# Rework of the routed-row and count matmuls inside the attention tiles, plus added waits at the first query step and in the expert output scatter

A Trainium2 kernel in raw Bass, reviewed for correctness before it was run.

## The reference

~~~python
import numpy as np
import jax
import jax.numpy as jnp
def _softmax(x, axis=-1):
    return jax.nn.softmax(x, axis=axis)
def _gelu(x):
    return jax.nn.gelu(x, approximate=True)
def _silu(x):
    return jax.nn.silu(x)
def _sigmoid(x):
    return jax.nn.sigmoid(x)
def _layernorm(x, axis=-1, eps=1e-05):
    m = jnp.mean(x, axis=axis, keepdims=True)
    v = jnp.var(x, axis=axis, keepdims=True)
    return (x - m) / jnp.sqrt(v + eps)
def _scatter_add(tgt, idx, src, axis=0):
    return tgt.at[idx].add(src)
def _segment_sum(src, seg, n):
    return jax.ops.segment_sum(src, seg, n)
kernel_name = 'mk_adaln_d1_jaxref_r8_2d4b5d'
def setup_inputs(seed: int=0):
    np.random.seed(seed)
    _w = jnp.asarray
    def _L0_attn_setup():
        import jax, jax.numpy as jnp
        import numpy as np
        B, S, H = (4, 256, 256)
        key = jax.random.key(seed)
        k1, k2, k3 = jax.random.split(key, 3)
        xav_qkv = float(np.sqrt(6.0 / (H + 3 * H)))
        xav_out = float(np.sqrt(6.0 / (H + H)))
        return {'hidden_states': jax.random.normal(k1, (B, S, H), dtype=jnp.float32), 'w_qkv': jax.random.uniform(k2, (3 * H, H), minval=-xav_qkv, maxval=xav_qkv, dtype=jnp.float32), 'b_qkv': jnp.zeros((3 * H,), dtype=jnp.float32), 'w_out': jax.random.uniform(k3, (H, H), minval=-xav_out, maxval=xav_out, dtype=jnp.float32), 'b_out': jnp.zeros((H,), dtype=jnp.float32)}
    _L0_attn_in = _L0_attn_setup()
    def _L0_ffn_setup():
        import jax, jax.numpy as jnp
        import numpy as np
        COST_LAMBDA = 1e-07
        HID = [128, 256, 384, 512, 128, 256, 384, 512]
        TOP_K = 2
        def _gelu(v):
            return jax.nn.gelu(v, approximate=False)
        def _forward(x, down_w, down_b, up_w, up_b, router_w, router_b, shared_w1, shared_b1, shared_w2, shared_b2, core_w, core_b, expert_params):
            E = len(expert_params)
            h = x @ down_w + down_b
            cost = jnp.array([w1.shape[0] * w1.shape[1] + w2.shape[0] * w2.shape[1] for w1, _, w2, _ in expert_params], jnp.float32)
            logits = x @ router_w + router_b - COST_LAMBDA * cost
            probs = jax.nn.softmax(logits, axis=-1)
            topv, topi = jax.lax.top_k(probs, TOP_K)
            gate = jax.nn.softmax(topv, axis=-1)
            out = jnp.zeros_like(h)
            for k in range(TOP_K):
                mask = jax.nn.one_hot(topi[..., k], E, dtype=h.dtype)
                acc = jnp.zeros_like(h)
                for e, (w1, b1, w2, b2) in enumerate(expert_params):
                    hm = h * mask[..., e:e + 1]
                    acc = acc + (_gelu(_gelu(hm) @ w1 + b1) @ w2 + b2)
                out = out + acc * gate[..., k:k + 1]
            out = out + 0.1 * (_gelu(_gelu(h) @ shared_w1 + shared_b1) @ shared_w2 + shared_b2)
            out = out @ up_w + up_b
            out = out + (_gelu(x) @ core_w + core_b)
            return out
        key = jax.random.key(seed)
        ks = iter(jax.random.split(key, 80))
        def W(shape):
            return jax.random.normal(next(ks), shape, jnp.float32) * 0.02
        B, T, D, L = (4, 256, 256, 128)
        inp = {'x': jax.random.normal(next(ks), (B, T, D), jnp.float32)}
        inp['down_w'] = W((D, L))
        inp['down_b'] = jnp.zeros((L,), jnp.float32)
        inp['up_w'] = W((L, D))
        inp['up_b'] = jnp.zeros((D,), jnp.float32)
        inp['router_w'] = W((D, len(HID)))
        inp['router_b'] = jnp.zeros((len(HID),), jnp.float32)
        inp['shared_w1'] = W((L, L))
        inp['shared_b1'] = jnp.zeros((L,), jnp.float32)
        inp['shared_w2'] = W((L, L))
        inp['shared_b2'] = jnp.zeros((L,), jnp.float32)
        inp['core_w'] = W((D, D))
        inp['core_b'] = jnp.zeros((D,), jnp.float32)
        for e, h in enumerate(HID):
            inp[f'e{e}_w1'] = W((L, h))
            inp[f'e{e}_b1'] = jnp.zeros((h,), jnp.float32)
            inp[f'e{e}_w2'] = W((h, L))
            inp[f'e{e}_b2'] = jnp.zeros((L,), jnp.float32)
        return inp
    _L0_ffn_in = _L0_ffn_setup()
    _L0_c = _w((lambda *s: np.random.randn(*s).astype(np.float32) * 0.05)(4, 256))
    _L0_wmod = _w((lambda *s: np.random.randn(*s).astype(np.float32) * 0.05)(256, 6 * 256) * 256 ** (-0.5))
    _d = {'L0_attn_hidden_states': _L0_attn_in['hidden_states'], 'L0_attn_w_qkv': _L0_attn_in['w_qkv'], 'L0_attn_b_qkv': _L0_attn_in['b_qkv'], 'L0_attn_w_out': _L0_attn_in['w_out'], 'L0_attn_b_out': _L0_attn_in['b_out'], 'L0_ffn_down_w': _L0_ffn_in['down_w'], 'L0_ffn_down_b': _L0_ffn_in['down_b'], 'L0_ffn_up_w': _L0_ffn_in['up_w'], 'L0_ffn_up_b': _L0_ffn_in['up_b'], 'L0_ffn_router_w': _L0_ffn_in['router_w'], 'L0_ffn_router_b': _L0_ffn_in['router_b'], 'L0_ffn_shared_w1': _L0_ffn_in['shared_w1'], 'L0_ffn_shared_b1': _L0_ffn_in['shared_b1'], 'L0_ffn_shared_w2': _L0_ffn_in['shared_w2'], 'L0_ffn_shared_b2': _L0_ffn_in['shared_b2'], 'L0_ffn_core_w': _L0_ffn_in['core_w'], 'L0_ffn_core_b': _L0_ffn_in['core_b'], 'L0_ffn_e0_w1': _L0_ffn_in['e0_w1'], 'L0_ffn_e0_b1': _L0_ffn_in['e0_b1'], 'L0_ffn_e0_w2': _L0_ffn_in['e0_w2'], 'L0_ffn_e0_b2': _L0_ffn_in['e0_b2'], 'L0_ffn_e1_w1': _L0_ffn_in['e1_w1'], 'L0_ffn_e1_b1': _L0_ffn_in['e1_b1'], 'L0_ffn_e1_w2': _L0_ffn_in['e1_w2'], 'L0_ffn_e1_b2': _L0_ffn_in['e1_b2'], 'L0_ffn_e2_w1': _L0_ffn_in['e2_w1'], 'L0_ffn_e2_b1': _L0_ffn_in['e2_b1'], 'L0_ffn_e2_w2': _L0_ffn_in['e2_w2'], 'L0_ffn_e2_b2': _L0_ffn_in['e2_b2'], 'L0_ffn_e3_w1': _L0_ffn_in['e3_w1'], 'L0_ffn_e3_b1': _L0_ffn_in['e3_b1'], 'L0_ffn_e3_w2': _L0_ffn_in['e3_w2'], 'L0_ffn_e3_b2': _L0_ffn_in['e3_b2'], 'L0_ffn_e4_w1': _L0_ffn_in['e4_w1'], 'L0_ffn_e4_b1': _L0_ffn_in['e4_b1'], 'L0_ffn_e4_w2': _L0_ffn_in['e4_w2'], 'L0_ffn_e4_b2': _L0_ffn_in['e4_b2'], 'L0_ffn_e5_w1': _L0_ffn_in['e5_w1'], 'L0_ffn_e5_b1': _L0_ffn_in['e5_b1'], 'L0_ffn_e5_w2': _L0_ffn_in['e5_w2'], 'L0_ffn_e5_b2': _L0_ffn_in['e5_b2'], 'L0_ffn_e6_w1': _L0_ffn_in['e6_w1'], 'L0_ffn_e6_b1': _L0_ffn_in['e6_b1'], 'L0_ffn_e6_w2': _L0_ffn_in['e6_w2'], 'L0_ffn_e6_b2': _L0_ffn_in['e6_b2'], 'L0_ffn_e7_w1': _L0_ffn_in['e7_w1'], 'L0_ffn_e7_b1': _L0_ffn_in['e7_b1'], 'L0_ffn_e7_w2': _L0_ffn_in['e7_w2'], 'L0_ffn_e7_b2': _L0_ffn_in['e7_b2'], 'L0_c': _L0_c, 'L0_wmod': _L0_wmod}
    _x0 = _d['L0_attn_hidden_states']
    _d['L0_attn_hidden_states'] = jax.random.normal(jax.random.fold_in(jax.random.key(seed), 1), (4, 1024, 256), dtype=_x0.dtype)
    del _x0
    return _d
def reference(L0_attn_hidden_states, L0_attn_w_qkv, L0_attn_b_qkv, L0_attn_w_out, L0_attn_b_out, L0_ffn_down_w, L0_ffn_down_b, L0_ffn_up_w, L0_ffn_up_b, L0_ffn_router_w, L0_ffn_router_b, L0_ffn_shared_w1, L0_ffn_shared_b1, L0_ffn_shared_w2, L0_ffn_shared_b2, L0_ffn_core_w, L0_ffn_core_b, L0_ffn_e0_w1, L0_ffn_e0_b1, L0_ffn_e0_w2, L0_ffn_e0_b2, L0_ffn_e1_w1, L0_ffn_e1_b1, L0_ffn_e1_w2, L0_ffn_e1_b2, L0_ffn_e2_w1, L0_ffn_e2_b1, L0_ffn_e2_w2, L0_ffn_e2_b2, L0_ffn_e3_w1, L0_ffn_e3_b1, L0_ffn_e3_w2, L0_ffn_e3_b2, L0_ffn_e4_w1, L0_ffn_e4_b1, L0_ffn_e4_w2, L0_ffn_e4_b2, L0_ffn_e5_w1, L0_ffn_e5_b1, L0_ffn_e5_w2, L0_ffn_e5_b2, L0_ffn_e6_w1, L0_ffn_e6_b1, L0_ffn_e6_w2, L0_ffn_e6_b2, L0_ffn_e7_w1, L0_ffn_e7_b1, L0_ffn_e7_w2, L0_ffn_e7_b2, L0_c, L0_wmod):
    def _L0_attn_ref(hidden_states, w_qkv, b_qkv, w_out, b_out):
        import jax, jax.numpy as jnp
        import numpy as np
        B, S, H = (4, 256, 256)
        Bc, Sc, Hc = hidden_states.shape
        scaling = jnp.sqrt(jnp.asarray(Hc, hidden_states.dtype))
        qkv = jnp.einsum('bsh,oh->bso', hidden_states, w_qkv) + b_qkv
        q, k, v = jnp.split(qkv, 3, axis=-1)
        scores = jnp.einsum('bqh,bkh->bqk', q, k) / scaling
        probs = jax.nn.softmax(scores, axis=-1)
        context = jnp.einsum('bqk,bkh->bqh', probs, v)
        out = jnp.einsum('bsh,oh->bso', context, w_out) + b_out
        return out
    def _L0_ffn_ref(x, down_w, down_b, up_w, up_b, router_w, router_b, shared_w1, shared_b1, shared_w2, shared_b2, core_w, core_b, e0_w1, e0_b1, e0_w2, e0_b2, e1_w1, e1_b1, e1_w2, e1_b2, e2_w1, e2_b1, e2_w2, e2_b2, e3_w1, e3_b1, e3_w2, e3_b2, e4_w1, e4_b1, e4_w2, e4_b2, e5_w1, e5_b1, e5_w2, e5_b2, e6_w1, e6_b1, e6_w2, e6_b2, e7_w1, e7_b1, e7_w2, e7_b2):
        import jax, jax.numpy as jnp
        import numpy as np
        COST_LAMBDA = 1e-07
        HID = [128, 256, 384, 512, 128, 256, 384, 512]
        TOP_K = 2
        def _gelu(v):
            return jax.nn.gelu(v, approximate=False)
        def _forward(x, down_w, down_b, up_w, up_b, router_w, router_b, shared_w1, shared_b1, shared_w2, shared_b2, core_w, core_b, expert_params):
            E = len(expert_params)
            h = x @ down_w + down_b
            cost = jnp.array([w1.shape[0] * w1.shape[1] + w2.shape[0] * w2.shape[1] for w1, _, w2, _ in expert_params], jnp.float32)
            logits = x @ router_w + router_b - COST_LAMBDA * cost
            probs = jax.nn.softmax(logits, axis=-1)
            topv, topi = jax.lax.top_k(probs, TOP_K)
            gate = jax.nn.softmax(topv, axis=-1)
            out = jnp.zeros_like(h)
            for k in range(TOP_K):
                mask = jax.nn.one_hot(topi[..., k], E, dtype=h.dtype)
                acc = jnp.zeros_like(h)
                for e, (w1, b1, w2, b2) in enumerate(expert_params):
                    hm = h * mask[..., e:e + 1]
                    acc = acc + (_gelu(_gelu(hm) @ w1 + b1) @ w2 + b2)
                out = out + acc * gate[..., k:k + 1]
            out = out + 0.1 * (_gelu(_gelu(h) @ shared_w1 + shared_b1) @ shared_w2 + shared_b2)
            out = out @ up_w + up_b
            out = out + (_gelu(x) @ core_w + core_b)
            return out
        ep = [(e0_w1, e0_b1, e0_w2, e0_b2), (e1_w1, e1_b1, e1_w2, e1_b2), (e2_w1, e2_b1, e2_w2, e2_b2), (e3_w1, e3_b1, e3_w2, e3_b2), (e4_w1, e4_b1, e4_w2, e4_b2), (e5_w1, e5_b1, e5_w2, e5_b2), (e6_w1, e6_b1, e6_w2, e6_b2), (e7_w1, e7_b1, e7_w2, e7_b2)]
        return _forward(x, down_w, down_b, up_w, up_b, router_w, router_b, shared_w1, shared_b1, shared_w2, shared_b2, core_w, core_b, ep)
    x = L0_attn_hidden_states
    mod = (_silu(L0_c) @ L0_wmod).reshape(L0_c.shape[0], 6, 1, -1)
    sa, ca, ga, sb, cb, gb = (mod[:, 0], mod[:, 1], mod[:, 2], mod[:, 3], mod[:, 4], mod[:, 5])
    ga = (2 * (ga >= 0) - 1) * jnp.maximum(jnp.abs(ga), 0.25)
    gb = (2 * (gb >= 0) - 1) * jnp.maximum(jnp.abs(gb), 0.25)
    h = _layernorm(x, axis=-1) * (1 + ca) + sa
    x = x + ga * _L0_attn_ref(h, L0_attn_w_qkv, L0_attn_b_qkv, L0_attn_w_out, L0_attn_b_out)
    h = _layernorm(x, axis=-1) * (1 + cb) + sb
    x = x + gb * _L0_ffn_ref(h, L0_ffn_down_w, L0_ffn_down_b, L0_ffn_up_w, L0_ffn_up_b, L0_ffn_router_w, L0_ffn_router_b, L0_ffn_shared_w1, L0_ffn_shared_b1, L0_ffn_shared_w2, L0_ffn_shared_b2, L0_ffn_core_w, L0_ffn_core_b, L0_ffn_e0_w1, L0_ffn_e0_b1, L0_ffn_e0_w2, L0_ffn_e0_b2, L0_ffn_e1_w1, L0_ffn_e1_b1, L0_ffn_e1_w2, L0_ffn_e1_b2, L0_ffn_e2_w1, L0_ffn_e2_b1, L0_ffn_e2_w2, L0_ffn_e2_b2, L0_ffn_e3_w1, L0_ffn_e3_b1, L0_ffn_e3_w2, L0_ffn_e3_b2, L0_ffn_e4_w1, L0_ffn_e4_b1, L0_ffn_e4_w2, L0_ffn_e4_b2, L0_ffn_e5_w1, L0_ffn_e5_b1, L0_ffn_e5_w2, L0_ffn_e5_b2, L0_ffn_e6_w1, L0_ffn_e6_b1, L0_ffn_e6_w2, L0_ffn_e6_b2, L0_ffn_e7_w1, L0_ffn_e7_b1, L0_ffn_e7_w2, L0_ffn_e7_b2)
    return x
_drawn_inputs = setup_inputs
def setup_inputs(seed=0):
    import zlib
    import numpy as np
    out = dict(_drawn_inputs(seed))
    spreads = {'L0_attn_b_qkv': (0.0, 0.333),
     'L0_attn_b_out': (0.0, 0.339),
     'L0_ffn_down_b': (0.0, 0.8),
     'L0_ffn_up_b': (0.0, 0.334),
     'L0_ffn_router_b': (0.0, 0.8),
     'L0_ffn_shared_b1': (0.0, 0.8),
     'L0_ffn_shared_b2': (0.0, 0.8),
     'L0_ffn_core_b': (0.0, 0.308),
     'L0_ffn_e0_b1': (0.0, 0.8),
     'L0_ffn_e0_b2': (0.0, 0.8),
     'L0_ffn_e1_b1': (0.0, 0.8),
     'L0_ffn_e1_b2': (0.0, 0.8),
     'L0_ffn_e2_b1': (0.0, 0.8),
     'L0_ffn_e2_b2': (0.0, 0.8),
     'L0_ffn_e3_b1': (0.0, 0.8),
     'L0_ffn_e3_b2': (0.0, 0.8),
     'L0_ffn_e4_b1': (0.0, 0.8),
     'L0_ffn_e4_b2': (0.0, 0.8),
     'L0_ffn_e5_b1': (0.0, 0.8),
     'L0_ffn_e5_b2': (0.0, 0.8),
     'L0_ffn_e6_b1': (0.0, 0.8),
     'L0_ffn_e6_b2': (0.0, 0.8),
     'L0_ffn_e7_b1': (0.0, 0.8),
     'L0_ffn_e7_b2': (0.0, 0.8)}
    factors = {'L0_attn_w_qkv': 2.668,
     'L0_ffn_down_w': 8.0,
     'L0_ffn_up_w': 3.468,
     'L0_ffn_router_w': 8.0,
     'L0_ffn_shared_w1': 8.0,
     'L0_ffn_shared_w2': 8.0,
     'L0_ffn_e0_w1': 8.0,
     'L0_ffn_e0_w2': 8.0,
     'L0_ffn_e1_w1': 8.0,
     'L0_ffn_e1_w2': 8.0,
     'L0_ffn_e2_w1': 8.0,
     'L0_ffn_e2_w2': 8.0,
     'L0_ffn_e3_w1': 8.0,
     'L0_ffn_e3_w2': 8.0,
     'L0_ffn_e4_w1': 8.0,
     'L0_ffn_e4_w2': 8.0,
     'L0_ffn_e5_w1': 8.0,
     'L0_ffn_e5_w2': 8.0,
     'L0_ffn_e6_w1': 8.0,
     'L0_ffn_e6_w2': 8.0,
     'L0_ffn_e7_w1': 8.0,
     'L0_ffn_e7_w2': 8.0}
    for name, (base, spread) in spreads.items():
        noise = np.random.default_rng([zlib.crc32(name.encode()), seed]).standard_normal(out[name].shape)
        drawn = base * np.exp(spread * noise) if base else spread * noise
        out[name] = jnp.asarray(drawn.astype(out[name].dtype))
    for name, factor in factors.items():
        out[name] = (out[name] * factor).astype(out[name].dtype)
    return out
~~~

## The kernel before

This version failed with a data race:

~~~text
RaceCondition: Single-core race (core 0)
WRITE(ql) without proper synchronization with prior op READ(grow) that updates rows_stored to 16, but this WRITE only waited on rows_stored >= 0. The prior op is SDMA packets on HWDGE queue of SP (qSPDynamicHW) engines 0,1,2,3 (#7 on engine 0).
Prior Instruction I-60 :  SP DMACopy wait:S[grow_made]>=1 out=[dt.float32@rows_dram_set:[[1024, 4], [1, 1024]]] in=[dt.float32@grow_set:[[1024, 4], [1, 1024]]] queue=qSPDynamicHW mode=Copy oob_is_err=True cce_op=AluOpType.bypass single_packet=False ant_dge_precooked=True  update:S[rows_stored]+=16
Current Instruction I-1110 : DVE TensorScalarPtr wait:S[qh_ready]>=1 out=[dt.float32r@ql_set:[[2048, 128], [1, 512]]] in=[dt.float32@sc_set:[[2048, 128], [1, 512]], dt.float32@bqk_set:[[2, 128], [1, 1]], dt.float32@qh_set:[[2048, 128], [1, 512]]] op0=AluOpType.add reverse0=False op1=AluOpType.subtract reverse1=False apply_transpose=False is_tensor_scalar_addr=False is_scalar_tensor_tensor=True is_tensor_tensor_scan=False negate_second_output=False  update:S[ql_ready]++1
~~~

Parts that the change does not touch are left out, as marked.

~~~python
import concourse.bass as bass
from concourse import mybir
from contextlib import ExitStack
B, S, D, L = 4, 1024, 256, 128
P = 128
DC = D // P
TB = S // P
CH = 512
HB = S // CH
NCH = B * HB
TC = CH // P
HID = [128, 256, 384, 512, 128, 256, 384, 512]
E = len(HID)
LN_EPS = 1e-5
COST_LAMBDA = 1e-7
SCORE_SCALE = 1.0 / 16.0
assert SCORE_SCALE * SCORE_SCALE * D == 1.0
UNITS = [(0, 0)] + [(e + 1, j) for e, h in enumerate(HID) for j in range(h // P)]
NU = len(UNITS)
LAST_UNIT = {g: max(u for u, (gg, _) in enumerate(UNITS) if gg == g) for g in range(E + 1)}
FIRST_UNIT = {g: min(u for u, (gg, _) in enumerate(UNITS) if gg == g) for g in range(E + 1)}
GROUPS = E + 1
QU = max(h // P for h in HID)
TT = 512
JT = TT // P
REGION = B * S
NTILES = 2 * B * S // TT + E - 1
DUMMY = E * REGION
ROW = P + 4
GATE, IDX = P, P + 1
YROWS = 2 * B * S
# ... lines 32 to 35 left out
ALU = mybir.AluOpType
ACT = mybir.ActivationFunctionType
AX = mybir.AxisListType.X
# ... lines 39 to 54 left out
class Piece:
    def __init__(self, src, shape, turn=False, scale=1.0, hi=None, lo=None, expert=None, batch=None, dst=None):
        self.src, self.shape, self.turn, self.scale = src, shape, turn, scale
        self.hi, self.lo, self.expert, self.batch, self.dst = hi, lo, expert, batch, dst
# ... lines 59 to 61 left out
def adaln_block(nc, a, out):
    ctx = ExitStack()
    attn = ExitStack()
    K = Kept()
    K.hf_dram = nc.dram_tensor("hf_dram", (NCH, P, DC, CH), fp32, kind="Internal").ap()
    K.rows_dram = nc.dram_tensor("rows_dram", (B, 4, D), fp32, kind="Internal").ap()
    K.region = nc.dram_tensor("region", (DUMMY + TT, ROW), fp32, kind="Internal").ap()
    K.wexp = nc.dram_tensor("wexp", (E, P, 2, 2, QU * P), fp32, kind="Internal").ap()
    K.cg_dram = nc.dram_tensor("cg_dram", (B, P, 2, DC * D), fp32, kind="Internal").ap()
    K.ug_dram = nc.dram_tensor("ug_dram", (B, P, 2, D), fp32, kind="Internal").ap()
    K.y_dram = nc.dram_tensor("y_dram", (YROWS + TT, P), fp32, kind="Internal").ap()
    with ctx, attn:
        def keep(name, shape, dt=fp32, c=ctx):
            return c.enter_context(nc.sbuf_tensor(name, shape, dt))
        K.sems = lambda *names: [ctx.enter_context(nc.semaphore(n)) for n in names]
# ... lines 77 to 143 left out
def aggregate(v, dc, n, lo, hi, sem):
    for t in range(lo, hi):
        last = v.bn_aggr(n.mv[:, t, :], n.stat[:, t, :])
    dc.link(last)
    v.tensor_scalar(n.ve[:, lo:hi], n.mv[:, lo:hi, 1], LN_EPS, None, ALU.add).then_inc(sem, 1)
def root_and_shift(g, pc, n, lo, hi, halfneg, sem):
    g.tensor_scalar(n.nmr[:, lo:hi], n.mv[:, lo:hi, 0], -1.0, 0.0, ALU.mult, ALU.add)
    pc.link(g.tensor_tensor(n.rstd[:, lo:hi], n.ve[:, lo:hi], halfneg[:, lo:hi], ALU.pow))
    g.tensor_tensor(n.nmr[:, lo:hi], n.nmr[:, lo:hi], n.rstd[:, lo:hi], ALU.mult).then_inc(sem, 1)
def normalise(nc, n, dst, t, src, sem):
    nc.scalar.activation(dst, src, ACT.Identity, scale=n.rstd[:, t:t + 1], bias=n.nmr[:, t:t + 1]).then_inc(sem, 1)
def route(v, dve, dc, K, f, part):
    every = [P, TB, E]
    tiles = slice(f * TB, (f + 1) * TB)
    if part == 0:
        dve.wait_ge(K.lt_read, f + 2)
        dc.link(v.tensor_tensor(K.lo8, K.lt[:, :, 0:E], K.lt[:, :, E:2 * E], ALU.add))
        dc.link(v.tensor_tensor(K.lo8, K.lo8, K.rb_bc[:].unsqueeze(1).to_broadcast(every), ALU.add))
# ... lines 162 to 172 left out
        dc.link(last)
        v.tensor_tensor(K.mm[:, 0:TB, :], K.k01[:, :, 0, :], K.k01[:, :, 1, :], ALU.add).then_inc(K.mm_ready, 1)
    elif part == 1:
        dve.wait_ge(K.e_ready, f * 2 + 1)
# ... lines 177 to 180 left out
    else:
# ... lines 182 to 184 left out
        v.tensor_copy(K.pay[:, tiles, 0, GATE], K.g0[:])
        v.tensor_tensor(K.pay[:, tiles, 1, GATE], K.g1[:], K.g0[:], ALU.mult).then_inc(K.gates_ready, 1)
def place_rows(v, dve, dc, K, f, cnt):
    dve.wait_ge(K.cnt_ps, f + 1)
    dc.link(v.tensor_tensor(K.off[:], cnt[:, 0:TB, :], K.base[:].unsqueeze(1).to_broadcast([P, TB, E]), ALU.add))
# ... lines 190 to 193 left out
    dc.link(v.reduce_sum(K.posf[:], K.m01[:], AX))
    v.tensor_copy(K.pos[:, f], K.posf[:]).then_inc(K.pos_ready, 1)
def route_exp(nc, act, K, f, part):
    dst, src = ((K.e8, K.d8), (K.g1, K.dp))[part]
    act.wait_ge(K.d_ready, f * 2 + part + 1)
    nc.scalar.activation(dst[:], src[:], ACT.Exp).then_inc(K.e_ready, 1)
def count_rows(nc, pe, K, f, cnt):
    pe.wait_ge(K.mm_ready, f + 1)
    flat, dst = K.mm[:].rearrange("p t e -> p (t e)"), cnt.rearrange("p t e -> p (t e)")
# ... lines 203 to 206 left out
def scatter(nc, pool, K, f, lo, hi):
    if lo == 0:
        pool.wait_ge(K.pos_ready, f + 1)
        pool.wait_ge(K.gates_ready, f + 1)
        pool.wait_ge(K.filled[f], 16 * E if f else 16 * (E + 1))
    for n in range(lo, hi):
        t, k = n // 2, n % 2
        if n % TB == 0:
            pool.wait_ge(K.pay_ready, 2 * f + n // TB + 1)
        nc.gpsimd.indirect_dma_start(K.region, bass.IndirectOffsetOnAxis(ap=K.pos[:, f, t, k:k + 1], axis=0),
                                     K.pay[:, f * TB + t, k, :], None).then_inc(K.scattered, 16)
def prepare(nc, a, K):
    setup = ExitStack()
    with setup:
        def sbt(name, shape, dt=fp32):
            return setup.enter_context(nc.sbuf_tensor(name, shape, dt))
# ... lines 223 to 242 left out
        bank = [setup.enter_context(nc.psum_tensor(f"bank{k}", [P, 512], fp32)) for k in range(8)]
# ... lines 244 to 249 left out
        with nc.Block() as block:
            @block.sync
            def _(sp):
# ... lines 253 to 260 left out
                sp.wait_ge(grow_made, 1)
                sp.dma_start(K.rows_dram, grow[:]).then_inc(K.rows_stored, 16)
            @block.gpsimd
            def _(pool):
# ... lines 265 to 381 left out
            def _(pe):
                mm = nc.tensor.matmul
                def pair(dst, lhs, rhs):
                    for o in range(DC):
                        last = mm(dst, lhs(o), rhs(o), start=(o == 0), stop=(o == DC - 1))
# ... lines 387 to 403 left out
                for k in range(DC):
                    pair(bank[4 + k][:, 0:D], lambda o: wqkv[:, 2 * DC + o, k * P:(k + 1) * P],
                         lambda o: woT[:, o, :]).then_inc(fold_ps, 1)
                def columns(dst, segs, sem):
                    for w, seg in enumerate(segs):
                        for k in range(DC):
# ... lines 410 to 430 left out
def attention(nc, a, K, attn):
    def sbt(name, shape, dt=fp32):
        return attn.enter_context(nc.sbuf_tensor(name, shape, dt))
# ... lines 434 to 460 left out
    wtmp = sbt("wtmp", [P, L])
    zrow = sbt("zrow", [P, JT, ROW])
    zeros = sbt("zeros", [P, P])
    psc = ExitStack()
    sc = psc.enter_context(nc.psum_tensor("sc", [P, 2, S], fp32))
    ptp = psc.enter_context(nc.psum_tensor("ptp", [P, S], fp32))
    ob = [psc.enter_context(nc.psum_tensor(f"ob{k}", [P, 512], fp32)) for k in range(2)]
    quad = [sc[:, n // 2, (n % 2) * CH:(n % 2 + 1) * CH] for n in range(4)]
    lg_bank = (quad[0], ptp[:, 0:512])
    c_cols = ptp[:, CH:CH + 2 * E]
    c_once = c_cols.rearrange("p (e two) -> p e two", two=2)[:, :, 0]
    vbank = [ptp[:, 0:512], ptp[:, 512:1024], ob[0][:], ob[1][:]]
    spare = [ob[n][:, D:2 * D] for n in range(2)]
    cnt = spare[0][:, 0:(TB + 1) * E].rearrange("p (t e) -> p t e", e=E)
    w_in = K.sems("w_in0", "w_in1")
    w_stored = (K.w_stored0, K.w_stored1)
    turned_halves = [(pTh[:, n * TC:(n + 1) * TC, :].rearrange("p t q -> p (t q)"),
                      pTl[:, n * TC:(n + 1) * TC, :].rearrange("p t q -> p (t q)"),
                      ptp[:, n * CH:(n + 1) * CH]) for n in range(2)]
    (ga_in, gv_in, d_s, p_s, w_taken, w_split, z_made, fvar_ready, fshift_ready, xhatF_ready, turned,
     fturned, keys_ready, hff_ready, ht_ready, f_ready, q_ps, qh_ready, ql_ready, v_ps, vh_ready, vl_ready,
     sc_ready, negm_ready, p_ready, pt_ready, pth_ready, ptl_ready, pv_ready, xp_ready, x1_ready,
     lg_ps, lg_ready, lt_ready, cur_ready, rows_ps, rows_made, c_ps) = K.sems(
        "ga_in", "gv_in", "d_s", "p_s", "w_taken", "w_split", "z_made", "fvar_ready", "fshift_ready",
        "xhatF_ready", "turned", "fturned", "keys_ready", "hff_ready", "ht_ready", "f_ready", "q_ps",
        "qh_ready", "ql_ready", "v_ps", "vh_ready", "vl_ready", "sc_ready", "negm_ready", "p_ready",
        "pt_ready", "pth_ready", "ptl_ready", "pv_ready", "xp_ready", "x1_ready", "lg_ps",
        "lg_ready", "lt_ready", "cur_ready", "rows_ps", "rows_made", "c_ps")
    xvar_ready, xshift_ready, xhat_ready, lt_read = (
        K.xvar_ready, K.xshift_ready, K.xhat_ready, K.lt_read)
    one = lambda w: w.rearrange("p (n l) -> p n l", n=1)
    cols = lambda n, k: K.wexp[n, :, k, :, :]
    pieces = [Piece(a["down_w"].rearrange("(c p) l -> p c l", p=P), (DC, L), hi=drow[:, :, 0, :], lo=drow[:, :, 1, :])]
    for e in range(E):
        n = HID[e] // P
        pieces.append(Piece(a[f"e{e}_w1"].rearrange("l (q n) -> l q n", n=n), (P, n), turn=True, dst=K.wexp[e, :, 0, :, 0:n * P]))
        pieces.append(Piece(a[f"e{e}_w2"].rearrange("(p n) l -> p n l", n=n), (n, L), expert=e, dst=K.wexp[e, :, 1, :, 0:n * L]))
    pieces.append(Piece(one(a["shared_w1"]), (1, P), hi=K.sw1[:, 0:1, :], lo=K.sw1[:, 1:2, :]))
    pieces.append(Piece(one(a["shared_w2"]), (1, L), scale=0.1, hi=K.sw2[:, 0:1, :], lo=K.sw2[:, 1:2, :]))
    for b in range(B):
        pieces.append(Piece(a["core_w"].rearrange("(c p) n -> p c n", p=P), (DC, D), batch=b, dst=K.cg_dram[b]))
        pieces.append(Piece(one(a["up_w"]), (1, D), batch=b, dst=K.ug_dram[b]))
    out_of = [k for k, piece in enumerate(pieces) if piece.dst is not None]
    FIRST_PIECES = 11
    PER_BATCH = -(-(len(pieces) - FIRST_PIECES) // (B - 1))
    share = lambda b: range(0 if b == 0 else FIRST_PIECES + (b - 1) * PER_BATCH,
                            min(len(pieces), FIRST_PIECES + b * PER_BATCH))
    def staged(k):
        s0, s1 = pieces[k].shape
        return stage[:, k % 2, 0:s0 * s1].rearrange("p (x y) -> p x y", x=s0)
    SPARE = [("rows", 0), ("rows", 1), ("rows", 2), ("rows", 3), ("count", None), ("rows", 4), ("rows", 5), ("rows", 6),
             ("rows", 7)]
    def row(t):
        return x_all[:, t, :]
    with nc.Block() as block:
        @block.sync
        def _(sp):
            sp.wait_ge(K.rows_stored, 16)
            sp.dma_start(gv_bc[:], K.rows_dram[:, 3, :].partition_broadcast(P)).then_inc(gv_in, 16)
            sp.dma_start(ga_bc[:], K.rows_dram[:, 0, :].partition_broadcast(P)).then_inc(ga_in, 16)
            def load(k):
                if k >= 2:
                    sp.wait_ge(w_taken, k - 1)
                sp.dma_start(staged(k), pieces[k].src).then_inc(w_in[k % 2], 16)
                if pieces[k].batch is not None:
                    sp.dma_start(grow[:, k % 2, :], K.rows_dram[pieces[k].batch, 1, :].partition_broadcast(P)).then_inc(w_in[k % 2], 16)
            def store(k):
                if pieces[k].dst is not None:
                    n = out_of.index(k)
                    wide = pieces[k].dst.shape[-1]
                    sp.wait_ge(w_split, n + 1)
                    sp.dma_start(pieces[k].dst, wst[:, n % 2, :, 0:wide].bitcast(fp32)).then_inc(w_stored[n % 2], 16)
            def fill(q):
                for e in range(E):
# ... lines 535 to 557 left out
        def _(pool):
            g = nc.gpsimd
            pc = Chain(pool, p_s)
            def split_piece(k):
# ... lines 562 to 591 left out
                pool.sem_inc(w_taken, 1)
            def inverse_root(n, lo, hi, seen, count, made):
                pool.wait_ge(seen, count)
                root_and_shift(g, pc, n, lo, hi, K.halfneg, made)
            pc.link(g.memset(zeros[:], 0.0))
            pc.link(g.memset(zrow[:], 0.0))
            g.iota(zrow[:, :, IDX].bitcast(u32), pattern=[[1, JT]], base=YROWS, channel_multiplier=JT).then_inc(z_made, 1)
            pool.wait_ge(K.a0_made, 1)
            for e in range(E):
# ... lines 601 to 621 left out
        def _(dve):
# ... lines 623 to 632 left out
            def split_ffn(f, half):
                cols = slice(half * CH, (half + 1) * CH)
                for c in range(DC):
                    dve.wait_ge(hff_ready, f * 4 + 2 * half + c + 1)
                    dc.link(v.tensor_copy(fh[:, c, cols], hff[:, c, :]))
                    v.tensor_tensor(fl[:, c, cols], hff[:, c, :], fh[:, c, cols].bitcast(fp32), ALU.subtract).then_inc(f_ready, 1)
            def row_max(b, t):
                dve.wait_ge(sc_ready, b * TB + t + 1)
                dc.link(v.reduce_max(mx[:, t:t + 1], sc[:, t % 2, :], AX))
                v.tensor_scalar(negm[:, t:t + 1], mx[:, t:t + 1], -SCORE_SCALE, None, ALU.mult).then_inc(negm_ready, 1)
            def residual(b, t):
                dve.wait_ge(pv_ready, b * TB + t + 1)
                dc.link(v.reciprocal(rinv[:, t:t + 1], rsum[:, t:t + 1]))
                dc.link(v.scalar_tensor_tensor(ot[:], ob[t % 2][:, 0:D], rinv[:, t:t + 1], ga_bc[:, b, :], ALU.mult, ALU.mult))
                v.tensor_tensor(row(b * TB + t), ot[:], row(b * TB + t), ALU.add).then_inc(x1_ready, 1)
            def stats1(b, t):
                dve.wait_ge(x1_ready, b * TB + t + 1)
                return v.bn_stats(norm["F"].stat[:, t, :], row(b * TB + t))
            def queries_low(p, n):
                half, c = n // 2, n % 2
                cols = slice(half * CH, (half + 1) * CH)
                dve.wait_ge(qh_ready, p * 4 + n + 1)
                v.scalar_tensor_tensor(ql[:, c, cols], quad[n], bqk[:, c:c + 1], qh[:, c, cols].bitcast(fp32),
                                       ALU.add, ALU.subtract).then_inc(ql_ready, 1)
            def values_low(p, n):
                dve.wait_ge(vh_ready, p * 4 + n + 1)
                pair = slice(2 * n, 2 * n + 2)
                v.tensor_tensor(vl[:, pair, :].rearrange("p t d -> p (t d)"), vbank[n],
                                vh[:, pair, :].rearrange("p t d -> p (t d)").bitcast(fp32), ALU.subtract).then_inc(vl_ready, 1)
            def take_logits(f):
                dve.wait_ge(lt_ready, (f + 1) * HB)
                v.tensor_copy(K.lt[:].rearrange("p t e -> p (t e)"), ob[0][:, 0:TB * 2 * E]).then_inc(lt_read, 1)
            def take_rows(f, j, src):
                dve.wait_ge(rows_ps, f * TB + j + 1)
                v.reduce_sum(K.pay[:, f * TB + j, 0, 0:L], src.rearrange("p (w l) -> p l w", w=2), AX).then_inc(rows_made, 1)
            def take_spare(f, n):
                kind, j = SPARE[n]
                if kind == "rows":
                    take_rows(f, j, spare[n % 2])
                else:
                    place_rows(v, dve, dc, K, f, cnt)
            def tiles(b, routed, more):
                nP, nF = norm["P"], norm["F"]
                for t in range(TB):
                    for n, (high, low, bank) in enumerate(turned_halves):
                        dve.wait_ge(pth_ready, 2 * (b * TB + t) + n + 1)
                        v.tensor_tensor(low, bank, high.bitcast(fp32), ALU.subtract).then_inc(ptl_ready, 1)
                    if t + 2 < TB:
                        row_max(b, t + 2)
                    if more and t >= TB - 2:
                        split_keys(b + 1, t - TB + 2)
                    if more and t == TB - 1:
                        queries_low(b + 1, 0)
                        queries_low(b + 1, 1)
                    if t >= 2:
                        stats1(b, t - 2)
                    if t:
                        dve.wait_ge(xp_ready, b * TB + t)
                        residual(b, t - 1)
                    if routed:
                        for n in (2 * t, 2 * t + 1):
                            if n < len(SPARE):
                                take_spare(b - 1, n)
                        if t < 3:
                            route(v, dve, dc, K, b - 1, t)
                    if more and t < 4:
                        for k in (2 * t, 2 * t + 1):
                            last = v.bn_stats(nP.stat[:, k, :], row((b + 1) * TB + k))
                        if t == 3:
                            dc.link(last)
                            aggregate(v, dc, nP, 0, TB, xvar_ready)
                    if t == 4:
                        v.tensor_copy(cur[:, 1].unsqueeze(1), modc[:, b:b + 1, 2:4, :]).then_inc(cur_ready, 1)
                        if more:
                            v.tensor_copy(cur[:, 0].unsqueeze(1), modc[:, b + 1:b + 2, 0:2, :]).then_inc(cur_ready, 1)
                    if t == 5:
                        dve.wait_ge(x1_ready, b * TB + 5)
                        aggregate(v, dc, nF, 0, TC, fvar_ready)
                stats1(b, TB - 2)
            def boundary(f, has_last, has_next):
# ... lines 713 to 727 left out
                if has_last and not has_next:
                    dve.wait_ge(c_ps, 1)
                    v.tensor_scalar(K.tail[:, :, QU], c_once, -1.0, None, ALU.mult)
                    v.tensor_scalar(K.cb[:, 0:1], K.b2c[:, 0:1], 0.1, None, ALU.mult)
                    dc.link(v.tensor_tensor(K.cb[:, 1:], c_once, K.b2c[:, 1:], ALU.add))
                    v.reduce_sum(K.call[:], K.cb[:], AX)
                if has_last:
                    split_ffn(f, 0)
# ... lines 736 to 738 left out
                    values_low(p, 2)
                if has_last:
                    split_ffn(f, 1)
                if has_next:
                    values_low(p, 3)
                    row_max(p, 0)
                    row_max(p, 1)
                if has_last:
                    take_logits(f)
                else:
                    dve.sem_inc(lt_read, 1)
                if has_last and not has_next:
                    for j in range(TB):
                        take_rows(f, j, quad[j % 4][:, 0:2 * L])
                if not has_last:
                    dve.wait_ge(K.x_in, 16 * (B - 1))
                    dve.wait_ge(ga_in, 16)
            boundary(-1, False, True)
            for b in range(B):
                tiles(b, b > 0, b + 1 < B)
                boundary(b, True, b + 1 < B)
        @block.scalar
        def _(act):
            sa = nc.scalar.activation
            def softmax(b, t):
                act.wait_ge(negm_ready, b * TB + t + 1)
# ... lines 765 to 789 left out
            def queries_high(p, n):
                half, c = n // 2, n % 2
                act.wait_ge(q_ps, p * 4 + n + 1)
                sa(qh[:, c, half * CH:(half + 1) * CH], quad[n], ACT.Identity, bias=bqk[:, c:c + 1]).then_inc(qh_ready, 1)
            def values_high(p, n):
                act.wait_ge(v_ps, p * 4 + n + 1)
# ... lines 796 to 809 left out
            def double_rows(f, half):
                act.wait_ge(rows_made, f * TB + (half + 1) * TC)
                tiles = slice(f * TB + half * TC, f * TB + (half + 1) * TC)
                sa(K.pay[:, tiles, 1, 0:L], K.pay[:, tiles, 0, 0:L], ACT.Copy).then_inc(K.pay_ready, 1)
            def tiles(b, routed, more):
                softmax(b, 0)
                for t in range(TB):
# ... lines 817 to 821 left out
                    if routed and t in (3, 5):
                        double_rows(b - 1, (t - 3) // 2)
                    if more and t >= TB - 2:
                        modulate_keys(b + 1, t - TB + 2)
                    if t + 1 < TB:
                        softmax(b, t + 1)
                    if more and t in (5, 6):
                        normalise_next(b + 1, (t - 5) * TC, (t - 4) * TC)
                    if t == (TB - 1 if more else TB - 2):
                        normalise_ffn(b, 0)
                    if not more and t == TB - 1:
                        modulate_ffn(b, 0)
                    if more and t == TB - 1:
                        queries_high(b + 1, 0)
                        queries_high(b + 1, 1)
            def boundary(f, has_last, has_next):
                p = f + 1
                if not has_last:
                    modulate_keys(p, 0)
                    modulate_keys(p, 1)
                    queries_high(p, 0)
                    queries_high(p, 1)
                if has_next:
                    queries_high(p, 2)
                    queries_high(p, 3)
                if has_last and has_next:
                    modulate_ffn(f, 0)
                if has_next:
                    values_high(p, 0)
                    values_high(p, 1)
                if has_last:
                    normalise_ffn(f, 1)
                if has_next:
                    values_high(p, 2)
                if has_last and has_next:
                    logits(f, 0)
                if has_last:
                    modulate_ffn(f, 1)
                if has_last and not has_next:
                    logits(f, 0)
                if has_next:
# ... lines 863 to 873 left out
        def _(pe):
            mm = nc.tensor.matmul
            def ht(c, cols):
                return hTh[:, c, cols], hTl[:, c, cols]
            def turn(src, half, wait_sem, count, sem):
                for c in range(DC):
                    for t in range(TC):
                        if c == 0:
                            pe.wait_ge(wait_sem, count - TC + t + 1)
                        last = nc.tensor.transpose(quad[2 * half + c][:, t * P:(t + 1) * P],
                                                   src[:, t, c * P:(c + 1) * P], ident[:])
# ... lines 885 to 903 left out
            def scores(b, t):
                for half in range(HB):
                    for k in range(DC):
                        cols = slice(t * P, (t + 1) * P)
                        last = matmul3(nc, sc[:, t % 2, half * CH:(half + 1) * CH], (qh[:, k, cols], ql[:, k, cols]),
                                       ht(k, slice(half * CH, (half + 1) * CH)), k == 0, k == DC - 1)
                last.then_inc(sc_ready, 1)
            def router(f, half):
                pe.wait_ge(f_ready, f * 4 + 2 * half + 2)
                cols = slice(half * CH, (half + 1) * CH)
                for k in range(DC):
                    mm(lg_bank[half][0:2 * E, :], K.rwp[:, k, :], fh[:, k, cols], start=(k == 0), stop=False)
                    last = mm(lg_bank[half][0:2 * E, :], K.rwh[:, k, :], fl[:, k, cols], start=False, stop=(k == DC - 1))
                last.then_inc(lg_ps, 1)
            def turn_logits(f, half):
                pe.wait_ge(lg_ready, f * HB + half + 1)
                for t in range(TC):
                    n = half * TC + t
                    last = nc.tensor.transpose(ob[0][:, n * 2 * E:(n + 1) * 2 * E], lg[:, t * P:(t + 1) * P],
                                               ident[0:2 * E, 0:2 * E])
                last.then_inc(lt_ready, 1)
            def rows(f, j, dst):
                cols = slice(j * P, (j + 1) * P)
                for k in range(DC):
                    both = drow[:, k].rearrange("p w l -> p (w l)")
                    mm(dst, fh[:, k, cols], both, start=(k == 0), stop=False)
                    last = mm(dst, fl[:, k, cols], both, start=False, stop=(k == DC - 1))
                last.then_inc(rows_ps, 1)
            def use_spare(f, n):
                kind, j = SPARE[n]
                held = [k for k, _ in SPARE[:max(n - 1, 0)]]
                if f or held:
                    pe.wait_ge(rows_made, f * TB + held.count("rows"))
                if "count" in held:
                    pe.wait_ge(K.pos_ready, f + 1)
                if kind == "rows":
                    rows(f, j, spare[n % 2])
                else:
                    count_rows(nc, pe, K, f, cnt)
            def tiles(b, routed, more):
                for t in range(TB):
                    pe.wait_ge(p_ready, b * TB + t + 1)
                    if t == 0:
                        pe.wait_ge(vl_ready, b * 4 + 4)
                    else:
                        pe.wait_ge(ptl_ready, 2 * (b * TB + t))
                    for k in range(TB):
                        last = nc.tensor.transpose(ptp[:, k * P:(k + 1) * P], prob[:, t % 2, k * P:(k + 1) * P], ident[:])
                        if k % TC == TC - 1:
                            last.then_inc(pt_ready, 1)
                    if t + 2 < TB:
                        scores(b, t + 2)
                    elif more:
                        turn_keys(b + 1, t + 2 - TB)
                    elif t == TB - 1:
                        turn_ffn(b, 0)
                    if more and t == TB - 1:
                        queries(b + 1, 0)
                    if routed:
                        for n in (2 * t, 2 * t + 1):
                            if n < len(SPARE):
                                use_spare(b - 1, n)
                    if t >= 2:
                        pe.wait_ge(x1_ready, b * TB + t - 1)
                    if t == 0:
                        pe.wait_ge(lt_read, b + 1)
                    for k in range(TB):
                        if k % TC == 0:
                            pe.wait_ge(ptl_ready, 2 * (b * TB + t) + k // TC + 1)
                        last = matmul3(nc, ob[t % 2][:, 0:D], (pTh[:, k, :], pTl[:, k, :]),
                                       (vh[:, k, :], vl[:, k, :]), k == 0, k == TB - 1)
                    last.then_inc(pv_ready, 1)
            def boundary(f, has_last, has_next):
                p = f + 1
                if not has_last:
                    turn_keys(p, 0)
                    turn_keys(p, 1)
                    queries(p, 0)
                if has_next:
                    queries(p, 1)
                    pe.wait_ge(ql_ready, p * 4 + 2)
                if has_last and has_next:
                    turn_ffn(f, 0)
                if has_next:
                    values(p, 0)
                    values(p, 1)
                if has_last and not has_next:
                    pe.wait_ge(w_taken, len(pieces))
                    for e in range(E):
                        last = mm(c_cols[:, 2 * e:2 * e + 2], K.u0[:, e, :], K.ones2[:], start=True, stop=True)
                    last.then_inc(c_ps, 1)
                    turn_ffn(f, 1)
                if has_last:
                    pe.wait_ge(x1_ready, f * TB + TB)
                if has_next:
                    values(p, 2)
# ... lines 1000 to 1004 left out
                elif has_last:
                    turn_logits(f, 0)
                if has_last and has_next:
                    turn_ffn(f, 1)
                if has_last and has_next:
                    pe.wait_ge(vl_ready, p * 4 + 3)
                    turn_logits(f, 0)
                if has_next:
                    scores(p, 0)
                if has_last:
                    router(f, 1)
                if has_next:
                    scores(p, 1)
                if has_last:
                    turn_logits(f, 1)
                if has_last and not has_next:
                    for j in range(TB):
                        if j >= 4:
                            pe.wait_ge(rows_made, f * TB + j - 3)
                        rows(f, j, quad[j % 4][:, 0:2 * L])
            boundary(-1, False, True)
            for b in range(B):
                tiles(b, b > 0, b + 1 < B)
                boundary(b, True, b + 1 < B)
    psc.close()
def experts(nc, out, K, ctx):
    def sbt(name, shape, dt=fp32):
        return ctx.enter_context(nc.sbuf_tensor(name, shape, dt))
    x_all, pay, ident, tail = K.x_all, K.pay, K.ident, K.tail
    NA, NPIN, LAG = 4, 4, 2
    NIN = NCH + NTILES
    UNITS_OF = lambda n: [n] if n < NCH else [NCH + QU * (n - NCH) + u for u in range(QU)]
    NM = NCH + QU * NTILES
# ... lines 1038 to 1063 left out
    tin = psc.enter_context(nc.psum_tensor("tin", [P, 2, CH], fp32))
    pre = psc.enter_context(nc.psum_tensor("pre", [P, 3, CH], fp32))
    acc = psc.enter_context(nc.psum_tensor("acc", [P, 2, CH], fp32))
    tout = psc.enter_context(nc.psum_tensor("tout", [P, JT, P], fp32))
# ... lines 1068 to 1093 left out
    with nc.Block() as block:
        @block.sync
        def _(sp):
# ... lines 1097 to 1118 left out
            for q in range(B):
                sp.wait_ge(K.filled[q], 16 * (E + 1) if q == 0 else 16 * E)
            sp.wait_ge(K.w_zeroed, 16 * 4 * sum(h // P < QU for h in HID))
            for i in range(NTILES):
# ... lines 1123 to 1129 left out
                if i >= NPIN:
                    sp.wait_ge(y_sent[i % 2], 16 * JT * ((i - NPIN) // 2 + 1))
                sp.dma_start(pin[:, i % NPIN].rearrange("p j w -> p (j w)"),
                             K.region[bass.ds(lo, TT)].rearrange("(p j) w -> p (j w)", p=P)).then_inc(pin_in[i % NPIN], 16)
# ... lines 1134 to 1139 left out
            for n in range(2):
                sp.wait_ge(y_sent[n], 16 * JT * ((NTILES - n + 1) // 2))
            for c in range(NCH):
                if c >= 2:
# ... lines 1144 to 1203 left out
        def _(dve):
# ... lines 1205 to 1239 left out
            def tile_sum(i):
                dve.wait_ge(a_used, NCH + QU * (i + 1))
                if i >= 2:
                    dve.wait_ge(tout_ps, i - 1)
                v.tensor_scalar(os[:, i % 2, :], acc[:, (NCH + i) % 2, :], tl[:, i % NPIN, QU:QU + 1], None, ALU.add).then_inc(os_ready, 1)
            def tile_out(i):
                dve.wait_ge(tout_ps, i + 1)
                if i >= 2:
                    dve.wait_ge(y_sent[i % 2], 16 * JT * (i // 2))
                v.tensor_tensor(ysb[:, i % 2], tout[:], pin[:, i % NPIN, :, GATE:GATE + 1].to_broadcast([P, JT, P]),
                                ALU.mult).then_inc(om_ready, 1)
# ... lines 1251 to 1301 left out
        def _(pool):
            g = nc.gpsimd
            def x_low(c):
                pool.wait_ge(gxf_ready, c + 1)
                g.tensor_tensor(gxl[:, c % 2], gxf[:], gxh[:, c % 2].bitcast(fp32), ALU.subtract).then_inc(gxl_ready, 1)
            def add_rows(n):
                pool.wait_ge(xop_ready, n + 1)
                b = n // (2 * HB)
                pair = x_all[:, 2 * n:2 * n + 2, :]
                g.tensor_tensor(pair, pair, row2[:, b:b + 1, :].to_broadcast([P, 2, D]), ALU.add).then_inc(xr_ready, 1)
            def send(i):
                pool.wait_ge(om_ready, i + 1)
                for j in range(JT):
                    g.indirect_dma_start(K.y_dram, bass.IndirectOffsetOnAxis(
                        ap=pin[:, i % NPIN, j, IDX:IDX + 1].bitcast(u32), axis=0), ysb[:, i % 2, j, :], None).then_inc(y_sent[i % 2], 16)
            for c in range(NCH):
                x_low(c)
                if 3 <= c < 7:
                    scatter(nc, pool, K, B - 1, (c - 3) * 4, (c - 2) * 4)
            pool.wait_ge(row2_in, 16)
            for i in range(NTILES):
                if i < 2 * NCH:
                    add_rows(i)
                send(i)
            for c in range(NCH):
# ... lines 1327 to 1329 left out
        def _(pe):
            mm = nc.tensor.matmul
            def turn_in(n):
                if n >= 2:
# ... lines 1334 to 1400 left out
            def next_in(i):
                pe.wait_ge(pin_in[i % NPIN], 32 * (i // NPIN + 1))
                turn_in(NCH + i)
            pe.wait_ge(K.pos_ready, B)
            next_in(0)
            for i in range(NTILES):
# ... lines 1407 to 1447 left out
_ARGS = {'x': 'L0_attn_hidden_states', 'w_qkv': 'L0_attn_w_qkv', 'b_qkv': 'L0_attn_b_qkv', 'w_out': 'L0_attn_w_out',
# ... lines 1449 to 1455 left out
def kernel(**inputs):
# ... lines 1457 to 1462 left out
    for short, name in _ARGS.items():
        v = _np.ascontiguousarray(inputs[name])
        arrays[f"in_{short}_dram"] = v
        args[short] = nc.dram_tensor(f"in_{short}_dram", v.shape, _mybir.dt.from_np(v.dtype), kind="ExternalInput").ap()
    o = nc.dram_tensor("out_0_dram", (B, S, D), _mybir.dt.float32, kind="ExternalOutput").ap()
# ... lines 1468 to 1471 left out
~~~

## The change

The change orders the first write of `ql` after the store of `grow`, whose SBUF it reuses, by making ScalarE wait for `rows_stored`. It stops sharing an `ob` bank between the P·V result and the routed rows or counts. Rows are now made two tiles at a time in the whole bank at t = 0, 1, 3, 4, and the count is made at t = 2. Each is consumed before the P·V matmuls take that bank. The expert output scatters are serialised tile by tile, because padding rows of different tiles go to the same dummy rows of `y_dram`.

~~~diff
--- before.py
+++ after.py
@@ -469,10 +469,10 @@
     lg_bank = (quad[0], ptp[:, 0:512])
     c_cols = ptp[:, CH:CH + 2 * E]
     c_once = c_cols.rearrange("p (e two) -> p e two", two=2)[:, :, 0]
     vbank = [ptp[:, 0:512], ptp[:, 512:1024], ob[0][:], ob[1][:]]
-    spare = [ob[n][:, D:2 * D] for n in range(2)]
-    cnt = spare[0][:, 0:(TB + 1) * E].rearrange("p (t e) -> p t e", e=E)
+    ROWS_AT, COUNT_AT = {0: 0, 1: 2, 3: 4, 4: 6}, 2
+    cnt = ob[COUNT_AT % 2][:, 0:(TB + 1) * E].rearrange("p (t e) -> p t e", e=E)
     w_in = K.sems("w_in0", "w_in1")
     w_stored = (K.w_stored0, K.w_stored1)
     turned_halves = [(pTh[:, n * TC:(n + 1) * TC, :].rearrange("p t q -> p (t q)"),
                       pTl[:, n * TC:(n + 1) * TC, :].rearrange("p t q -> p (t q)"),
@@ -507,10 +507,8 @@
                             min(len(pieces), FIRST_PIECES + b * PER_BATCH))
     def staged(k):
         s0, s1 = pieces[k].shape
         return stage[:, k % 2, 0:s0 * s1].rearrange("p (x y) -> p x y", x=s0)
-    SPARE = [("rows", 0), ("rows", 1), ("rows", 2), ("rows", 3), ("count", None), ("rows", 4), ("rows", 5), ("rows", 6),
-             ("rows", 7)]
     def row(t):
         return x_all[:, t, :]
     with nc.Block() as block:
         @block.sync
@@ -662,22 +660,21 @@
             def take_logits(f):
                 dve.wait_ge(lt_ready, (f + 1) * HB)
                 v.tensor_copy(K.lt[:].rearrange("p t e -> p (t e)"), ob[0][:, 0:TB * 2 * E]).then_inc(lt_read, 1)
             def take_rows(f, j, src):
-                dve.wait_ge(rows_ps, f * TB + j + 1)
-                v.reduce_sum(K.pay[:, f * TB + j, 0, 0:L], src.rearrange("p (w l) -> p l w", w=2), AX).then_inc(rows_made, 1)
-            def take_spare(f, n):
-                kind, j = SPARE[n]
-                if kind == "rows":
-                    take_rows(f, j, spare[n % 2])
-                else:
-                    place_rows(v, dve, dc, K, f, cnt)
+                dve.wait_ge(rows_ps, f * TB + j + 2)
+                v.reduce_sum(K.pay[:, f * TB + j:f * TB + j + 2, 0, 0:L], src.rearrange("p (t w l) -> p t l w", t=2, w=2),
+                             AX).then_inc(rows_made, 2)
             def tiles(b, routed, more):
                 nP, nF = norm["P"], norm["F"]
                 for t in range(TB):
                     for n, (high, low, bank) in enumerate(turned_halves):
                         dve.wait_ge(pth_ready, 2 * (b * TB + t) + n + 1)
                         v.tensor_tensor(low, bank, high.bitcast(fp32), ALU.subtract).then_inc(ptl_ready, 1)
+                    if routed and t in ROWS_AT:
+                        take_rows(b - 1, ROWS_AT[t], ob[t % 2][:])
+                    if routed and t == COUNT_AT:
+                        place_rows(v, dve, dc, K, b - 1, cnt)
                     if t + 2 < TB:
                         row_max(b, t + 2)
                     if more and t >= TB - 2:
                         split_keys(b + 1, t - TB + 2)
@@ -689,11 +686,8 @@
                     if t:
                         dve.wait_ge(xp_ready, b * TB + t)
                         residual(b, t - 1)
                     if routed:
-                        for n in (2 * t, 2 * t + 1):
-                            if n < len(SPARE):
-                                take_spare(b - 1, n)
                         if t < 3:
                             route(v, dve, dc, K, b - 1, t)
                     if more and t < 4:
                         for k in (2 * t, 2 * t + 1):
@@ -747,10 +741,10 @@
                     take_logits(f)
                 else:
                     dve.sem_inc(lt_read, 1)
                 if has_last and not has_next:
-                    for j in range(TB):
-                        take_rows(f, j, quad[j % 4][:, 0:2 * L])
+                    for n in range(TB // 2):
+                        take_rows(f, 2 * n, quad[n])
                 if not has_last:
                     dve.wait_ge(K.x_in, 16 * (B - 1))
                     dve.wait_ge(ga_in, 16)
             boundary(-1, False, True)
@@ -838,8 +832,9 @@
                 p = f + 1
                 if not has_last:
                     modulate_keys(p, 0)
                     modulate_keys(p, 1)
+                    act.wait_ge(K.rows_stored, 16)
                     queries_high(p, 0)
                     queries_high(p, 1)
                 if has_next:
                     queries_high(p, 2)
@@ -922,25 +917,15 @@
                     last = nc.tensor.transpose(ob[0][:, n * 2 * E:(n + 1) * 2 * E], lg[:, t * P:(t + 1) * P],
                                                ident[0:2 * E, 0:2 * E])
                 last.then_inc(lt_ready, 1)
             def rows(f, j, dst):
-                cols = slice(j * P, (j + 1) * P)
-                for k in range(DC):
-                    both = drow[:, k].rearrange("p w l -> p (w l)")
-                    mm(dst, fh[:, k, cols], both, start=(k == 0), stop=False)
-                    last = mm(dst, fl[:, k, cols], both, start=False, stop=(k == DC - 1))
-                last.then_inc(rows_ps, 1)
-            def use_spare(f, n):
-                kind, j = SPARE[n]
-                held = [k for k, _ in SPARE[:max(n - 1, 0)]]
-                if f or held:
-                    pe.wait_ge(rows_made, f * TB + held.count("rows"))
-                if "count" in held:
-                    pe.wait_ge(K.pos_ready, f + 1)
-                if kind == "rows":
-                    rows(f, j, spare[n % 2])
-                else:
-                    count_rows(nc, pe, K, f, cnt)
+                for n in range(2):
+                    cols = slice((j + n) * P, (j + n + 1) * P)
+                    for k in range(DC):
+                        both = drow[:, k].rearrange("p w l -> p (w l)")
+                        mm(dst[:, n * 2 * L:(n + 1) * 2 * L], fh[:, k, cols], both, start=(k == 0), stop=False)
+                        last = mm(dst[:, n * 2 * L:(n + 1) * 2 * L], fl[:, k, cols], both, start=False, stop=(k == DC - 1))
+                last.then_inc(rows_ps, 2)
             def tiles(b, routed, more):
                 for t in range(TB):
                     pe.wait_ge(p_ready, b * TB + t + 1)
                     if t == 0:
@@ -950,24 +935,28 @@
                     for k in range(TB):
                         last = nc.tensor.transpose(ptp[:, k * P:(k + 1) * P], prob[:, t % 2, k * P:(k + 1) * P], ident[:])
                         if k % TC == TC - 1:
                             last.then_inc(pt_ready, 1)
+                    if t >= 2:
+                        pe.wait_ge(x1_ready, b * TB + t - 1)
+                    if t == 0:
+                        pe.wait_ge(lt_read, b + 1)
+                    if routed and t in ROWS_AT:
+                        rows(b - 1, ROWS_AT[t], ob[t % 2][:])
+                    if routed and t == COUNT_AT:
+                        count_rows(nc, pe, K, b - 1, cnt)
                     if t + 2 < TB:
                         scores(b, t + 2)
                     elif more:
                         turn_keys(b + 1, t + 2 - TB)
                     elif t == TB - 1:
                         turn_ffn(b, 0)
                     if more and t == TB - 1:
                         queries(b + 1, 0)
-                    if routed:
-                        for n in (2 * t, 2 * t + 1):
-                            if n < len(SPARE):
-                                use_spare(b - 1, n)
-                    if t >= 2:
-                        pe.wait_ge(x1_ready, b * TB + t - 1)
-                    if t == 0:
-                        pe.wait_ge(lt_read, b + 1)
+                    if routed and t in ROWS_AT:
+                        pe.wait_ge(rows_made, (b - 1) * TB + ROWS_AT[t] + 2)
+                    if routed and t == COUNT_AT:
+                        pe.wait_ge(K.pos_ready, b)
                     for k in range(TB):
                         if k % TC == 0:
                             pe.wait_ge(ptl_ready, 2 * (b * TB + t) + k // TC + 1)
                         last = matmul3(nc, ob[t % 2][:, 0:D], (pTh[:, k, :], pTl[:, k, :]),
@@ -1017,12 +1006,10 @@
                     scores(p, 1)
                 if has_last:
                     turn_logits(f, 1)
                 if has_last and not has_next:
-                    for j in range(TB):
-                        if j >= 4:
-                            pe.wait_ge(rows_made, f * TB + j - 3)
-                        rows(f, j, quad[j % 4][:, 0:2 * L])
+                    for n in range(TB // 2):
+                        rows(f, 2 * n, quad[n])
             boundary(-1, False, True)
             for b in range(B):
                 tiles(b, b > 0, b + 1 < B)
                 boundary(b, True, b + 1 < B)
@@ -1310,8 +1297,10 @@
                 pair = x_all[:, 2 * n:2 * n + 2, :]
                 g.tensor_tensor(pair, pair, row2[:, b:b + 1, :].to_broadcast([P, 2, D]), ALU.add).then_inc(xr_ready, 1)
             def send(i):
                 pool.wait_ge(om_ready, i + 1)
+                if i:
+                    pool.wait_ge(y_sent[(i - 1) % 2], 16 * JT * ((i - 1) // 2 + 1))
                 for j in range(JT):
                     g.indirect_dma_start(K.y_dram, bass.IndirectOffsetOnAxis(
                         ap=pin[:, i % NPIN, j, IDX:IDX + 1].bitcast(u32), axis=0), ysb[:, i % 2, j, :], None).then_inc(y_sent[i % 2], 16)
             for c in range(NCH):
~~~

## The check

The check is the build for the chip, then a run in the instruction-level simulator with its race detector on. The run must end, and the outputs must be finite and agree with the reference within bounds. The ways it can end:

A. it passes
B. a data race: two accesses to the same memory (SBUF, PSUM or DRAM) that nothing orders, a PSUM bank conflict among them
C. a semaphore race: a wait that different increments can meet, or an increment or clear that is not ordered with a wait and can change what the wait sees
D. deadlock or hang: instructions wait on each other for ever, whether the build finds the cycle, the simulator stops, or the run times out
E. NaN or inf turns up in an output or on the way
F. wrong values: finite, but they differ from the reference by more than the check allows
G. a read of memory that was never written or still holds another tile's data, or an access out of bounds
H. the build refuses the kernel: no space, an operand or instruction that the hardware rules do not allow, or a check of the builder such as low-precision accumulation
I. the chip stops the program with an error

## The review, before the run

**The reported race.** `act.wait_ge(K.rows_stored, 16)` sits before `queries_high(p, 0)` in `boundary(-1)`. DVE writes `ql` only after `qh_ready`, so the order is DMA → ScalarE → DVE. Later ScalarE writes lie behind the same wait, as do DVE writes that follow them. SP already waits on `rows_stored`, so pieces split from its loads are covered. Writes before this point ran in the failing version without a report.

**`ob` before each new write.**
- t=0, `ob[0]`: its last readers are `values_low(p, 2)` and `take_logits`. PE waits `vl_ready >= b*4+4` and now `lt_read >= b+1` ahead of `rows`. `boundary(-1)` gives 1 and each later boundary adds 1, so the count fits.
- t=1, `ob[1]`: its last reader is `values_low(p, 3)`, covered by the same `vl_ready` wait.
- t=2, 3, 4: `x1_ready >= b*TB+t-1` means `residual(b, t-2)` is done, and that was the last reader of `ob[t%2]`.

**`ob` after each new write.** PE waits `rows_made >= (b-1)*TB + ROWS_AT[t] + 2`, or `pos_ready >= b` at t=2, before the P·V matmuls. DVE therefore never reads a bank that PE is writing. The skill's PSUM page makes any same-bank, same-quadrant overlap of two engines a collision, and the old half-bank sharing risked that.

**Accumulation bits.** In `rows` the n=0 group is closed before the n=1 group's `start` clears the bank's bits. Data is kept, and P·V later opens with its own start.

**Counts.** Rows 0,1 / 2,3 / 4,5 / 6,7 raise `rows_ps` and `rows_made` by 2 each, 8 per batch. DVE waits for `f*TB+j+2`, which gives 2, 4, 6, 8. `double_rows` needs 4 at t=3, reached at t=1, and 8 at t=5, reached at t=4. Batch 3 does its eight rows in the last boundary.

**Deadlock.** The `x1_ready` wait now precedes `scores(b, t+2)`.
- `residual(b, t-2)` runs in DVE step t-1, which needs `sc_ready` for t+1 and P·V of t-2. Both were issued by PE earlier.
- At t=7 PE waits for `residual(b, 5)` in DVE step 6. `split_keys(b+1, 0)` there needs only `turn_keys` from PE step 6.
- `count_rows` needs `mm_ready`, raised by `route` part 0 in DVE step 0.
- DVE takes rows or counts before `row_max(b, t+2)`, and PE issues them before `scores`. No cycle results.

**Last boundary.** Four pairs use the four `quad` banks once each, so no reuse wait is needed. `quad[0]` as logits bank is released by `lg_ready`; the others are released through the `f_ready` waits in `router`. `fh` and `fl` are rewritten only after DVE has seen all of that batch's `rows_ps`.

**Shapes.** `"p (t w l) -> p t l w"` on 512 columns gives [P,2,128,2]. The output slice of `K.pay` is [P,2,128]. `cnt` is 72 columns of `ob[0]`, and t=2 is even.

**Expert scatter.** Padding indices are `YROWS + 4p + j`, unique inside a tile but repeated over tiles. The wait `16*JT*((i-1)//2+1)` is exactly the total after send i-1 on its semaphore. Only one send is in flight, so no other increment can meet it.

**Numerics.** The same products are summed in the same order.

**Least trust.** `then_inc(rows_ps, 2)` and `then_inc(rows_made, 2)` come from compute instructions, while every other compute increment shown is 1. The skill's overview gives 1 for compute semaphores. If the builder takes that literally, it refuses the program. Nothing shown proves a refusal, and the counting is sound with steps of 2. Second is a later race that the early stop hid: attention scratch such as `zrow` or `wst` may still be read by DMAs when the experts phase reuses the space. That code is mostly not shown and is unchanged. The unserialised `scatter` into `K.region` relies on distinct rows being seen as distinct.

Chances: A 0.62, B 0.17, C 0.03, D 0.03, E 0.01, F 0.04, G 0.02, H 0.07, I 0.01.

Forecast: A

## The result

The version passed the check. It also gave the right result on a Trainium2 chip.

## Why

Three kinds of ordering carry this change: one added wait for reused SBUF, a new order inside the attention tiles, and one added wait between scatters. Only the first has an earlier run that shows it was needed.

**`ql` over `grow`.** The version before stopped on "WRITE(ql) without proper synchronization with prior op READ(grow)", where the write "only waited on rows_stored >= 0". The new line `act.wait_ge(K.rows_stored, 16)` stands before `queries_high(p, 0)` in `boundary(-1)`. DVE writes `ql` after `dve.wait_ge(qh_ready, p * 4 + n + 1)`, so DMA, ScalarE and DVE form a chain. Placed after both `queries_high` calls, the wait would not order the first `ql` writes (not run).

**`ob` before rows are written.** `rows` now fills all 512 columns of `ob[t % 2]`.
- At t=0 it covers columns that `take_logits` reads from `ob[0]`. The other PE waits do not cover that read: `vl_ready` and `p_ready` rest on `values_low(p, 3)` and `row_max(p, 0)`, and both stand before `take_logits` on DVE. Moving `pe.wait_ge(lt_read, b + 1)` ahead of `rows` orders it.
- At t=2, 3 and 4, `x1_ready >= b*TB + t - 1` shows `residual(b, t-2)` is done. The earlier `ptl_ready` wait cannot, because on DVE the subtractions of a step stand before its residual. Left in its old place, this wait would have let PE overwrite a bank still being read (not run).

**`ob` between rows and P·V.** DVE raises `ptl_ready` for step t before it runs `take_rows`, so that semaphore does not protect the rows. The added `pe.wait_ge(rows_made, (b - 1) * TB + ROWS_AT[t] + 2)` does. At t=2, `pe.wait_ge(K.pos_ready, b)` does the same for the count.

**No circle of waits.** At step t PE waits for `residual(b, t-2)`, which stands in DVE step t-1. Up to its residual, that step needs from PE the transposes, and any rows or count, of step t-1, the scores for t+1 (at t=7, turned keys instead if a batch follows) and P·V for t-2. PE issued these in steps t-1 and t-2, before its wait.

**Counts.** `rows_ps` and `rows_made` move by 2 four times a batch. Reads wait for 2, 4, 6 and 8 above `f * TB`. `double_rows` needs 4 and 8, reached in DVE steps 1 and 4. The run settles that the builder takes compute increments of 2 here.

**Two groups in one bank.** In `rows` the loop over `n` is outside the loop over `k`, so group 0 is complete before group 1 starts. With the loops exchanged, group 1's `start` would clear group 0's bits, and group 0's next matmul would overwrite its partial sum. That rule is on the Trainium skill's page "PSUM — Partial Sum Buffer" (exchange not run).

**Scatter of padding rows.** The indices come from `base=YROWS, channel_multiplier=JT`, so different tiles name the same spare rows of `y_dram`. Before send i, Pool waits for `16 * JT * ((i - 1) // 2 + 1)`, the whole total of send i-1 on its semaphore. Two sends never overlap.

**Not settled.** The earlier run stopped at `ql`, so it does not show whether the old half-bank sharing or the unserialised sends would have been reported. No run takes out one of the waits alone. The reuse of attention scratch by later phases is known only to have passed.

## On a chip

The PSUM skill page says that two engines meeting in one quadrant of a PSUM bank raise an error and spoil data on the chip. Here the chip gave the right result, so that doubt is closed for the run made, while other timings rest on the waits in the code.

## The review in hindsight

The forecast of A was right. The step that decided it was the treatment of each `ob` bank in two halves: what frees it before `rows` or `count_rows`, and what PE waits for before P·V takes it. The deadlock step then compared the moved `x1_ready` wait with the contents of DVE step t-1, which is the comparison the change calls for.

One step was weaker than it sounded: "Writes before this point ran in the failing version without a report." A run that stops at its first race vouches only for what it reached before stopping, and code order on one engine does not fix that for the others. The conclusion about `ql` does not depend on it.

The place named as deserving least trust, the increments of 2, proved harmless. The skill's overview gives 1 for compute semaphores, but this build and both runs accepted 2.

## What to carry to other kernels

When new work takes a whole PSUM bank that another result also uses, find a wait for the last reader before the first write, and another for the new reader before the bank goes back. Check that a wait already there covers the read itself: a semaphore raised earlier in the reader's step says nothing of the reads after it. When a wait is moved earlier, list what the signalling step needs and trace each need back, through other engines too, to see that none rests on work the waiting engine has yet to issue. When one race report stops a run, treat everything after it as unchecked.
